# A change to a kernel

A Trainium2 kernel in raw Bass. Each change is traced through the code before it is run; then its result is given, and at the end why.

## The inputs

From the reference program:

~~~python
kernel_name = 'mk_audio_tower_d1_tok_audfeat256_r4_e8a6c9'
~~~

The reference program's inputs, by name, type and shape:

~~~text
x: float32 [128, 375, 64]
L0_tok_A_log: float32 [3, 64, 64]
L0_tok_D: float32 [3, 64]
L0_tok_W_dbc: float32 [3, 129, 64]
L0_tok_W_dt: float32 [3, 64, 1]
L0_tok_b_dt: float32 [3, 64]
L0_attn_Wq: float32 [64, 64]
L0_attn_bq: float32 [64]
L0_attn_Wk: float32 [64, 64]
L0_attn_bk: float32 [64]
L0_attn_Wv: float32 [64, 64]
L0_attn_bv: float32 [64]
L0_ffn_gate_w: float32 [64, 16]
L0_ffn_gate_b: float32 [16]
L0_ffn_w1: float32 [16, 64, 128]
L0_ffn_b1: float32 [16, 128]
L0_ffn_w2: float32 [16, 128, 64]
L0_ffn_b2: float32 [16, 64]
L0_ffn_gamma: float32 [64]
L0_ffn_beta: float32 [64]
~~~

## The kernel

This version passes the check below. Parts that the changes do not touch are left out, as marked.

~~~python
from contextlib import ExitStack
import numpy as np
import concourse.bass as bass
from concourse import mybir
F32 = mybir.dt.float32
BF16 = mybir.dt.bfloat16
ACT = mybir.ActivationFunctionType
ALU = mybir.AluOpType
AX = mybir.AxisListType
BATCH, SEQ, D, NST, LAYERS = 128, 375, 64, 64, 3
PAIRS = BATCH // 2
LEN3 = (SEQ // 2) // 2
LENS = [4 * LEN3, 2 * LEN3, LEN3]
N = 4 * LEN3
GROUPS = [PAIRS, PAIRS // 2, PAIRS // 4]
CH = 16
BANK = 512
SPLITS = 3
RUN = 31
SLOTS = RUN + 1
SECT = 3 * RUN
UNIT = 2 * SECT
BLOCKS = UNIT // RUN
HALVES = 2 * BLOCKS
UNITS = [PAIRS * N // UNIT >> i for i in range(LAYERS)]
FIRST = [sum(UNITS[:i]) for i in range(LAYERS)]
TOTAL = sum(UNITS)
KROWS = 2 * SPLITS * SPLITS
DXROWS = 2 * SPLITS
RESET = -1e4
EP, QUADS = 4, 16
AROWS = EP * KROWS
TP, PIECES = 7, 5
UROWS = TP * KROWS
EH = D // 2
EB = D // 4
MIX = 4
LOG1P = (1.0, -0.49999902, 0.33329964, -0.24954133, 0.19675933, -0.15305576,
         0.10603626, -0.05695925, 0.01985131, -0.00324399)
def ssm_stage(nc, ctx, io, mem):
    def sb(name, shape, dt=F32):
        return ctx.enter_context(nc.sbuf_tensor(name, shape, dt))
    def ps(name, shape, dt=F32):
        return ctx.enter_context(nc.psum_tensor(name, shape, dt))
    def sem(name):
        return ctx.enter_context(nc.semaphore(name))
    x0, y_dram, xd_dram = io["x"], [mem[f"y{i}"] for i in range(LAYERS)], [mem[f"xd{i}"] for i in range(LAYERS)]
    u_dram, b_dram, d_dram = mem["u_parts"], mem["b_parts"], mem["d_parts"]
    w_a = [sb(f"w_a{i}", [AROWS, QUADS, 2 * NST], BF16) for i in range(LAYERS)]
    w_z = [sb(f"w_z{i}", [128, 128]) for i in range(LAYERS)]
    w_b = [sb(f"w_b{i}", [128, 128]) for i in range(LAYERS)]
    w_c = [sb(f"w_c{i}", [128, 128]) for i in range(LAYERS)]
    bias_dt = sb("bias_dt", [128, LAYERS])
    ident = sb("ident", [128, 128])
    perm = sb("perm", [128, 128])
    w_d = [sb(f"w_d{i}", [128, 128]) for i in range(LAYERS)]
    zeros = sb("zeros", [128, EH])
    ones = sb("ones", [128, 256])
    side = sb("side", [128, 2])
    rhs_a = [sb(f"rhs_a{i}", [AROWS, EP, QUADS, UNIT], BF16) for i in range(2)]
    rhs_u = [sb(f"rhs_u{i}", [UROWS, TP, 3, PIECES, 2, D], BF16) for i in range(2)]
    lhs_b = [sb(f"lhs_b{i}", [UROWS, 3, PIECES, 2, 2 * NST], BF16) for i in range(2)]
    dec = sb("dec", [128, 3, EH, SLOTS])
    parts_b = sb("parts_b", [SECT, 2, SPLITS, 2, 2, NST], BF16)
    mix = [sb(f"mix{i}", [128, BLOCKS, MIX, MIX, 2, 2 * MIX]) for i in range(2)]
    c_pad = [sb(f"c_pad{i}", [128, BLOCKS, SLOTS]) for i in range(2)]
    psD = [ps(f"psD{i}", [128, 2 * BANK]) for i in range(2)]
    psA = [ps(f"psA{i}", [128, BANK]) for i in range(2)]
    psY = ps("psY", [128, BANK])
    psM = ps("psM", [128, BANK])
    s = {k: sem(k) for k in (
        "setup_in", "setup_v", "setup_s", "setup_g", "setup_st", "setup_w",
        "x_in0", "x_in1", "yx_in", "xt_made", "xt_used", "d_ps", "d_done", "xd_out",
        "x_ps", "x_done", "z_ps", "z_abs", "z_done", "c_ps", "c_done", "b_ps", "b_done", "u_ps", "u_done",
        "chain", "z_sq", "pair", "product", "delta", "u_made", "d_split", "b_split", "u_split", "d_out", "b_out", "u_out",
        "a_in", "u_in", "b_in", "mix_done", "dx_full", "a_full", "carry_done", "exp_done", "scan_done",
        "mixed", "evac_done", "y_out")}
    outer, ctx = ctx, ExitStack()
    apart = sb("apart", [64, SPLITS, 2, 2, NST], BF16)
    arest = sb("arest", [64, NST])
    araw = sb("araw", [64, LAYERS, NST])
    aexp = sb("aexp", [64, NST])
    w0col = sb("w0col", [128, LAYERS])
    wdt_row = sb("wdt_row", [128, LAYERS, 128])
    wb_raw = sb("wb_raw", [128, LAYERS, 128])
    wc_raw = sb("wc_raw", [128, LAYERS, 128])
    dcol = sb("dcol", [128, LAYERS])
    halves = sb("halves", [128, 128])
    mask_z = sb("mask_z", [128, 128])
    mask_n = sb("mask_n", [128, 128])
    SETUP_IN = 16 * 11
    with nc.Block() as block:
        @block.sync
        def _(sp):
            for dst, src in ((w0col, "w0"), (bias_dt, "bdt"), (wb_raw, "wb"), (wc_raw, "wc"),
                             (dcol, "dcol"),
                             (mask_z, "mask_z"), (mask_n, "mask_n"), (ident, "ident"), (halves, "halves")):
                sp.dma_start(dst[:], io[src]).then_inc(s["setup_in"], 16)
            sp.dma_start(wdt_row[:], io["wdt"].partition_broadcast(128)).then_inc(s["setup_in"], 16)
            sp.dma_start(araw[:], io["A_log"].rearrange("l e n -> e l n")).then_inc(s["setup_in"], 16)
            for i in range(LAYERS):
                sp.wait_ge(s["setup_v"], 10 * i + 10)
                a_dram = io["a_dram"][i]
                sp.dma_start(a_dram.rearrange("j b e m -> e j b m"),
                             apart[:].rearrange("e j b c n -> e j b (c n)")).then_inc(s["setup_st"], 16)
                sp.wait_ge(s["setup_st"], 16 * (i + 1))
                for k in range(EP):
                    for j in range(SPLITS):
                        r = KROWS * k + 6 * j
                        src = a_dram[j][:, QUADS * k:QUADS * k + QUADS, :].rearrange("b e m -> b (e m)")
                        for q in range(SPLITS):
                            sp.dma_start(w_a[i][r + 2 * q:r + 2 * q + 2, :, :].rearrange("r c m -> r (c m)"),
                                         src).then_inc(s["setup_w"], 16)
            sp.wait_ge(s["setup_w"], 16 * LAYERS * EP * SPLITS * SPLITS)
        @block.gpsimd
        def _(pool):
            p = nc.gpsimd
            for i in range(2):
                p.memset(rhs_a[i][:].rearrange("p k c n -> p (k c n)").bitcast(F32), 0.0).then_inc(s["setup_g"], 1)
                p.memset(rhs_u[i][:].rearrange("p t c q g n -> p (t c q g n)").bitcast(F32),
                         0.0).then_inc(s["setup_g"], 1)
                p.memset(mix[i][:], 0.0).then_inc(s["setup_g"], 1)
                p.memset(c_pad[i][:], 0.0).then_inc(s["setup_g"], 1)
            p.memset(parts_b[:].rearrange("p b j g c n -> p (b j g c n)").bitcast(F32), 0.0).then_inc(s["setup_g"], 1)
            p.memset(dec[:], 0.0).then_inc(s["setup_g"], 1)
            p.memset(zeros[:], 0.0).then_inc(s["setup_g"], 1)
            p.memset(ones[:], 1.0).then_inc(s["setup_g"], 1)
        @block.scalar
        def _(act):
            act.wait_ge(s["setup_in"], SETUP_IN)
            for i in range(LAYERS):
                if i > 0:
                    act.wait_ge(s["setup_v"], 10 * i)
                nc.scalar.activation(aexp[:], araw[:, i, :], ACT.Exp).then_inc(s["setup_s"], 1)
        @block.vector
        def _(dve):
            v = nc.vector
            done = [0]
            def step(ins):
                done[0] += 1
                ins.then_inc(s["setup_v"], 1)
                dve.wait_ge(s["setup_v"], done[0])
            v.memset(psY[:], 0.0)
            dve.wait_ge(s["setup_in"], SETUP_IN)
            for i in range(LAYERS):
# ... lines 146 to 149 left out
                step(v.tensor_scalar(arest[:], aexp[:], 1e36, -1.0, ALU.min, ALU.mult))
                for j in range(SPLITS):
                    step(v.tensor_copy(apart[:, j, 0, 0, :], arest[:]))
                    if j < SPLITS - 1:
                        step(v.tensor_tensor(arest[:], arest[:], apart[:, j, 0, 0, :], ALU.subtract))
                    else:
                        step(v.tensor_copy(apart[:, :, 1, 1, :], apart[:, :, 0, 0, :]))
                step(v.tensor_scalar(w_z[i][:], wdt_row[:, i, :], w0col[:, i:i + 1], None, ALU.mult))
                step(v.tensor_tensor(w_z[i][:], w_z[i][:], mask_z[:], ALU.mult))
            for i in range(LAYERS):
# ... lines 160 to 175 left out
    z_abs = sb("z_abs", [128, UNIT])
    z_pos = sb("z_pos", [128, UNIT])
    z_exp = sb("z_exp", [128, UNIT])
    z_sq = sb("z_sq", [128, UNIT])
    poly = sb("poly", [128, UNIT])
    delta = sb("delta", [128, UNIT])
    u = sb("u", [128, UNIT])
    parts_d = sb("parts_d", [128, SPLITS, UNIT], BF16)
    rest_b = sb("rest_b", [SECT, 2, 128])
    rest_u = sb("rest_u", [SECT, 2, 128])
    parts_u = sb("parts_u", [SECT, SPLITS, 2, 2, D], BF16)
    yev = sb("yev", [128, BLOCKS, 2, D])
    def count(g, per, c):
        layer, k = g
        return k * per + (FIRST[layer] * per + c)
    def positive(v):
        return not isinstance(v, int) or v > 0
    def units(eng, emit):
        def nth(n):
            if n < 0 or n >= TOTAL:
                return None
            layer = max(i for i in range(LAYERS) if n >= FIRST[i])
            return (layer, n - FIRST[layer])
        for layer in range(LAYERS):
            G = UNITS[layer]
            def static(k):
                n = FIRST[layer] + k
                emit(nth(n), n % 2, *(nth(n + d) for d in (-1, 1, 2, 3)))
            static(0)
            static(1)
            with eng.Fori(1, G // 2 - 2) as i:
                for j in range(2):
                    emit(*((layer, i * 2 + (j + d)) if d is not None else j for d in (0, None, -1, 1, 2, 3)))
            for k in range(G - 4, G):
                static(k)
        return nth(TOTAL - 1)
    def ahead(g, nxt, i, d):
        return (g, i + d) if i + d < HALVES else (nxt, i + d - HALVES)
    with nc.Block() as block:
        @block.sync
        def _(sp):
            def load_x(g, par):
                layer, k = g
                if layer == 0:
                    pair = x0.rearrange("a (h f) t -> (a h) f t", h=2)[bass.ds(k - par, 2), :, :]
                    src = pair.rearrange("a f t -> (a f) t")[:, par * UNIT:(par + 1) * UNIT]
                    if positive(count(g, 1, -1)):
                        sp.wait_ge(s["d_ps"], count(g, 1, -1))
                        sp.wait_ge(s["u_made"], count(g, 1, -1))
                    sp.dma_start(xf[par][:], src).then_inc(s[f"x_in{par}"], 16)
                    return
                below = (layer - 1, k * 2)
                y_src, xd_src = (d[layer - 1].rearrange("(a h) t f -> a (h t) f", h=2)[bass.ds(k, 1), :, :].rearrange(
                    "a (s t w) f -> (a t) s (w f)", s=2, w=2) for d in (y_dram, xd_dram))
                made = k + (FIRST[layer] - FIRST[1])
                if positive(made):
                    sp.wait_ge(s["xt_made"], made)
                sp.wait_ge(s["y_out"], count(below, 128, 256))
                sp.wait_ge(s["xd_out"], count(below, 16, 32))
                for c, src in enumerate((y_src, xd_src)):
                    sp.dma_start(yx[:, c, :, :, :].rearrange("t s w f -> t s (w f)"), src).then_inc(s["yx_in"], 16)
            def store_parts(g, par):
                a_loads, u_loads, split = count(g, 64, 0), count(g, 112, 0), count(g, 4, 4)
                if positive(u_loads):
                    sp.wait_ge(s["b_in"], u_loads)
                    sp.wait_ge(s["u_in"], u_loads)
                sp.wait_ge(s["b_split"], split)
                for q in range(SPLITS):
                    sp.dma_start(b_dram[par, 6 * q:6 * q + 6].rearrange("r t s m -> t r (s m)"),
                                 parts_b[:].rearrange("t b j s c n -> t (b j) (s c n)")).then_inc(s["b_out"], 16)
                if positive(a_loads):
                    sp.wait_ge(s["a_in"], a_loads)
                sp.wait_ge(s["d_split"], split)
                for j in range(SPLITS):
                    for b in range(2):
                        sp.dma_start(d_dram[par, j, :, b].rearrange("q e t -> e q t"),
                                     parts_d[b:128:2, :, :]).then_inc(s["d_out"], 16)
                sp.wait_ge(s["u_split"], split)
                for j in range(SPLITS):
                    sp.dma_start(u_dram[par, j:KROWS:SPLITS].rearrange("r t s e -> t r (s e)"),
                                 parts_u[:].rearrange("t q b s e -> t (q b) (s e)")).then_inc(s["u_out"], 16)
            def load_rhs(g, par):
                stores, d_stores = count(g, 48, 48), count(g, 96, 96)
                made = count(g, 1, 1)
                a_used, u_used = count(g, 2 * HALVES, -2 * HALVES), count(g, HALVES, -HALVES)
                sp.wait_ge(s["d_done"], made)
                sp.wait_ge(s["d_out"], d_stores)
                if positive(a_used):
                    sp.wait_ge(s["a_full"], a_used)
                for k in range(EP):
                    src = d_dram[par].rearrange("j q b c t -> (j q b) (c t)")
                    sp.dma_start(rhs_a[par][KROWS * k:KROWS * (k + 1), k, :, :].rearrange("r c t -> r (c t)"),
                                 src[:, QUADS * UNIT * k:QUADS * UNIT * (k + 1)]).then_inc(s["a_in"], 16)
                sp.wait_ge(s["b_out"], stores)
                sp.wait_ge(s["u_out"], stores)
                if positive(u_used):
                    sp.wait_ge(s["dx_full"], u_used)
                for t in range(TP):
                    n = PIECES if t < TP - 1 else 1
                    rows = slice(KROWS * t, KROWS * (t + 1))
                    src = b_dram[par].rearrange("r (c t) s m -> r c (t s m)", t=RUN)
                    sp.dma_start(lhs_b[par][rows, :, 0:n, :, :].rearrange("r c q s m -> r c (q s m)"),
                                 src[:, :, 256 * PIECES * t:256 * (PIECES * t + n)]).then_inc(s["b_in"], 16)
                    src = u_dram[par].rearrange("r (c t) s e -> r c (t s e)", t=RUN)
                    sp.dma_start(rhs_u[par][rows, t, :, 0:n, :, :].rearrange("r c q s e -> r c (q s e)"),
                                 src[:, :, 128 * PIECES * t:128 * (PIECES * t + n)]).then_inc(s["u_in"], 16)
            def store_xd(g):
                layer, k = g
                dst = xd_dram[layer][bass.ds(k, 1), :, :].rearrange("a (s t) f -> (a t) s f", s=2)
                sp.dma_start(dst, xd[:]).then_inc(s["xd_out"], 16)
            def store_y(g):
                layer, k = g
                evacs = count(g, 2, 2)
                dst = y_dram[layer][bass.ds(k, 1), :, :].rearrange("a (c t) (b e) -> (a t b) c e", t=RUN, b=2)
                sp.wait_ge(s["evac_done"], evacs)
                for t in range(MIX):
                    for h in range(2):
                        r0, r1 = (2, 8) if t == 0 and h == 0 else (0, 8)
                        row = 2 * (16 * h + MIX * t - 1)
                        sp.dma_start(dst[row + r0:row + r1],
                                     yev[32 * t + 8 * h + r0:32 * t + 8 * h + r1, :, h, :]).then_inc(s["y_out"], 16)
            def emit(g, par, before, n1, n2, n3):
                if n1 is not None:
                    store_parts(n1, 1 - par)
                if n3 is not None:
                    load_x(n3, 1 - par)
                if n1 is not None:
                    load_rhs(n1, 1 - par)
                    store_xd(n1)
                if before is not None:
                    store_y(before)
            load_x((0, 0), 0)
            load_x((0, 1), 1)
            store_parts((0, 0), 0)
            load_rhs((0, 0), 0)
            store_xd((0, 0))
            load_x((0, 2), 0)
            last = units(sp, emit)
            store_y(last)
            sp.wait_ge(s["y_out"], count(last, 128, 128))
            sp.wait_ge(s["xd_out"], count(last, 16, 16))
        @block.tensor
        def _(pe):
            mm = nc.tensor.matmul
            def compact(g, par, i):
                layer, k = g
                if i == 0 and layer > 0:
                    pe.wait_ge(s["xt_made"], k + (FIRST[layer] - FIRST[1] + 1))
                    pe.wait_ge(s["d_done"], count(g, 1, 0))
                    for h in range(2):
                        ins = mm(psM[:, h * SECT:(h + 1) * SECT], xt[:, h, :],
                                 ident[0:SECT, 0:SECT], start=True, stop=True)
                    ins.then_inc(s["x_ps"], 1)
                if i == 2:
                    if layer == 0:
                        pe.wait_ge(s[f"x_in{par}"], (k - par) * 8 + 16)
                        if positive(count(g, 1, 0)):
                            pe.wait_ge(s["d_done"], count(g, 1, 0))
                    else:
                        pe.wait_ge(s["x_done"], k + (FIRST[layer] - FIRST[1] + 1))
                    mm(psM[:, 0:UNIT], w_z[layer][:], xf[par][:], start=True, stop=True).then_inc(s["z_ps"], 1)
                if i == 4:
                    pe.wait_ge(s["z_done"], count(g, 1, 1))
                    out = psM[:, 0:BLOCKS * SLOTS].rearrange("p (c t) -> p c t", t=SLOTS)[:, :, 1:SLOTS]
                    mm(out, w_c[layer][:], xf[par][:].rearrange("p (c t) -> p c t", t=RUN),
                       start=True, stop=True).then_inc(s["c_ps"], 1)
                if i == 6:
                    pe.wait_ge(s["c_done"], count(g, 1, 1))
                    for h in range(2):
                        ins = mm(psM[0:SECT, h * 128:(h + 1) * 128], xf[par][:, h * SECT:(h + 1) * SECT],
                                 w_b[layer][:], start=True, stop=True)
                    ins.then_inc(s["b_ps"], 1)
                if i == 8:
                    pe.wait_ge(s["b_done"], count(g, 1, 1))
                    pe.wait_ge(s["u_made"], count(g, 1, 1))
                    for h in range(2):
                        ins = mm(psM[0:SECT, h * 128:(h + 1) * 128], u[:, h * SECT:(h + 1) * SECT], perm[:],
                                 start=True, stop=True)
                    ins.then_inc(s["u_ps"], 1)
                if i == 10:
                    pe.wait_ge(s["u_done"], count(g, 1, 1))
                    for h in range(2):
                        ins = mm(psM[0:SECT, h * 128:(h + 1) * 128], xf[par][:, h * SECT:(h + 1) * SECT],
                                 w_d[layer][:], start=True, stop=True)
                    ins.then_inc(s["d_ps"], 1)
            def inputs(g, par, i):
                blk, h = i // 2, i % 2
                if i == 0:
                    pe.wait_ge(s["b_in"], count(g, 112, 112))
                    pe.wait_ge(s["u_in"], count(g, 112, 112))
                if positive(count(g, HALVES, i - 1)):
                    pe.wait_ge(s["scan_done"], count(g, HALVES, i - 1))
                sec, c = blk // 3, blk % 3
                for m in range(2):
                    e0 = (2 * h + m) * EB
                    out = psD[h][:, m * BANK:(m + 1) * BANK].rearrange("p (e t) -> p t e", t=SLOTS)
                    for q in range(PIECES):
                        T = TP if q == 0 else TP - 1
                        ins = mm(out[:, 1 + q:2 + q + PIECES * (T - 1):PIECES, :],
                                 lhs_b[par][0:KROWS * T, c, q, sec, :],
                                 rhs_u[par][0:KROWS * T, 0:T, c, q, sec, e0:e0 + EB], start=True, stop=True)
                ins.then_inc(s["dx_full"], 1)
            def decays(g, par, i):
                layer, _ = g
                blk, h = i // 2, i % 2
                if i == 0:
                    pe.wait_ge(s["a_in"], count(g, 64, 64))
                for m in range(2):
                    if positive(count(g, 2 * HALVES, 2 * i + m - 1)):
# ... lines 385 to 390 left out
            def outputs(g, par, blk, part):
# ... lines 392 to 405 left out
                if part == 1:
                    ins.then_inc(s["mixed"], 1)
            def emit(g, par, before, n1, n2, n3):
                for i in range(HALVES):
                    to, j = ahead(g, n1, i, 1)
                    if to is not None:
                        inputs(to, par if to is g else 1 - par, j)
                    to, j = ahead(g, n1, i, 2)
                    if to is not None:
                        decays(to, par if to is g else 1 - par, j)
                    if i >= 2:
                        outputs(g, par, i // 2 - 1, i % 2)
                    elif before is not None:
                        outputs(before, 1 - par, BLOCKS - 1, i)
                    if n2 is not None:
                        compact(n2, par, i)
            for k in range(2):
                for i in range(HALVES):
                    compact((0, k), k, i)
            inputs((0, 0), 0, 0)
            decays((0, 0), 0, 0)
# ... lines 427 to 431 left out
        def _(act):
            a = nc.scalar.activation
            def compact(g, par, i):
                layer, k = g
                b = bias_dt[:, layer:layer + 1]
                if i == 1 and layer > 0:
                    act.wait_ge(s["x_ps"], k + (FIRST[layer] - FIRST[1] + 1))
                    act.wait_ge(s["d_ps"], count(g, 1, -1))
                    act.wait_ge(s["u_made"], count(g, 1, -1))
                    a(xf[par][:], psM[:, 0:UNIT], ACT.Copy).then_inc(s["x_done"], 1)
                if i == 3:
                    act.wait_ge(s["z_ps"], count(g, 1, 1))
                    if positive(count(g, 1, 0)):
                        act.wait_ge(s["delta"], count(g, 1, 0))
                    a(z_abs[:], psM[:, 0:UNIT], ACT.Abs, bias=b).then_inc(s["z_abs"], 1)
                    a(z_pos[:], psM[:, 0:UNIT], ACT.Relu, bias=b).then_inc(s["z_done"], 1)
                    act.wait_ge(s["z_abs"], count(g, 2, 1))
                    a(z_exp[:], z_abs[:], ACT.Exp, scale=-1.0).then_inc(s["z_abs"], 1)
                if i == 5:
                    act.wait_ge(s["c_ps"], count(g, 1, 1))
                    if positive(count(g, 4, -4)):
                        act.wait_ge(s["mix_done"], count(g, 4, -4))
                    src = psM[:, 0:BLOCKS * SLOTS].rearrange("p (c t) -> p c t", t=SLOTS)[:, :, 1:SLOTS]
                    a(c_pad[par][:, :, 1:SLOTS], src, ACT.Copy).then_inc(s["c_done"], 1)
                if i == 7:
                    act.wait_ge(s["b_ps"], count(g, 1, 1))
                    if positive(count(g, 4, 0)):
                        act.wait_ge(s["b_split"], count(g, 4, 0))
                    a(rest_b[:].rearrange("t s m -> t (s m)"), psM[0:SECT, 0:256], ACT.Copy).then_inc(s["b_done"], 1)
                if i == 9:
                    act.wait_ge(s["u_ps"], count(g, 1, 1))
                    if positive(count(g, 4, 0)):
                        act.wait_ge(s["u_split"], count(g, 4, 0))
                    a(rest_u[:].rearrange("t s m -> t (s m)"), psM[0:SECT, 0:256], ACT.Copy).then_inc(s["u_done"], 1)
                if i == 11:
                    act.wait_ge(s["d_ps"], count(g, 1, 1))
                    if positive(count(g, 16, 0)):
                        act.wait_ge(s["xd_out"], count(g, 16, 0))
                    a(xd[:].rearrange("t s m -> t (s m)"), psM[0:SECT, 0:256], ACT.Copy).then_inc(s["d_done"], 1)
            def carry(g, par, i):
                layer, _ = g
                blk, h = i // 2, i % 2
                act.wait_ge(s["dx_full"], count(g, HALVES, i + 1))
                if positive(count(g, HALVES, i - 1)):
                    act.wait_ge(s["scan_done"], count(g, HALVES, i - 1))
                begins = blk == 0 and (layer > 0 or par == 0) or blk == 3 and layer == 2
                src = zeros[:] if begins else hst[:, (blk - 1) % 3, h * EH:(h + 1) * EH, RUN]
                dst = psD[h][:].rearrange("p (e t) -> p e t", t=SLOTS)[:, :, 0]
                a(dst, src, ACT.Copy).then_inc(s["carry_done"], 1)
            def decay(g, i):
                for m in range(2):
                    act.wait_ge(s["a_full"], count(g, 2 * HALVES, 2 * i + m + 1))
                    if m == 0 and positive(count(g, HALVES, i - 2)):
                        act.wait_ge(s["scan_done"], count(g, HALVES, i - 2))
                    a(dec[:, i % 3, m * EB:(m + 1) * EB, 1:SLOTS],
                      psA[m][:, 0:EB * RUN].rearrange("p (e t) -> p e t", t=RUN), ACT.Exp).then_inc(s["exp_done"], 1)
            def evac(g, half):
                act.wait_ge(s["mixed"], count(g, BLOCKS, 3 * half + 3))
                if half == 0 and positive(count(g, 128, 0)):
                    act.wait_ge(s["y_out"], count(g, 128, 0))
                a(yev[:, 3 * half:3 * half + 3, :, :].rearrange("p c h e -> p (c h e)"), psY[:, 0:384],
                  ACT.Copy).then_inc(s["evac_done"], 1)
            def emit(g, par, before, n1, n2, n3):
                for i in range(HALVES):
                    to, j = ahead(g, n1, i, 1)
                    if to is not None:
                        carry(to, par if to is g else 1 - par, j)
                    to, j = ahead(g, n1, i, 2)
                    if to is not None:
                        decay(to, j)
                    if i == 2 and before is not None:
                        evac(before, 1)
                    if i == 8:
                        evac(g, 0)
                    if n2 is not None:
                        compact(n2, par, i)
            for k in range(2):
                for i in range(HALVES):
                    compact((0, k), k, i)
            carry((0, 0), 0, 0)
            decay((0, 0), 0)
# ... lines 513 to 516 left out
        def _(dve):
            def scan(g, i):
                blk, h = i // 2, i % 2
                if h == 0 and positive(count(g, BLOCKS, blk - 2)):
                    dve.wait_ge(s["mixed"], count(g, BLOCKS, blk - 2))
                dve.wait_ge(s["exp_done"], count(g, 2 * HALVES, 2 * i + 2))
                dve.wait_ge(s["carry_done"], count(g, HALVES, i + 1))
                nc.vector.tensor_tensor_scan(
                    hst[:, blk % 3, h * EH:(h + 1) * EH, :].rearrange("p e t -> p (e t)"),
                    dec[:, i % 3, :, :].rearrange("p e t -> p (e t)"), psD[h][:],
                    0.0, ALU.mult, ALU.add).then_inc(s["scan_done"], 1)
            def emit(g, par, before, n1, n2, n3):
                for i in range(HALVES):
                    scan(g, i)
            units(dve, emit)
        @block.gpsimd
        def _(pool):
            p = nc.gpsimd
            POLY = 6
            made = {}
            def chained(g):
                def then(ins):
                    made["chain"] += 1
                    ins.then_inc(s["chain"], 1)
                    pool.wait_ge(s["chain"], count(g, POLY, made["chain"]))
                return then
            def combine(g):
                layer, k = g
                if layer == 0:
                    return
                n = FIRST[layer] - FIRST[1]
                pool.wait_ge(s["yx_in"], k * 32 + (n * 32 + 32))
                if positive(k + n):
                    pool.wait_ge(s["x_ps"], k + n)
                p.tensor_tensor(yx[:, 0, :, :, :], yx[:, 0, :, :, :], yx[:, 1, :, :, :],
                                ALU.add).then_inc(s["xt_used"], 1)
                pool.wait_ge(s["xt_used"], k + (n + 1))
                even, odd = (yx[:, 0, :, w, :].rearrange("t s (b e) -> t s b e", b=2) for w in range(2))
                p.tensor_tensor(xt[:].rearrange("t s (e b) -> t s b e", b=2), even, odd,
                                ALU.add).then_inc(s["xt_made"], 1)
            def mixers(g, par):
                pool.wait_ge(s["c_done"], count(g, 1, 1))
                if positive(count(g, BLOCKS, -BLOCKS)):
                    pool.wait_ge(s["mixed"], count(g, BLOCKS, -BLOCKS))
                for h in range(2):
                    src = c_pad[par][:, :, 16 * h:16 * h + 16].rearrange("p c (t r) -> p c t r", r=MIX)
                    for b in range(2):
                        at = mix[par][:, :, 0, 0, h, b:b + 1]
                        dst = bass.AP(tensor=at.tensor, offset=at.offset,
                                      ap=[at.ap[0], at.ap[1], [16 * MIX, MIX], [18, MIX]])
                        on = side[:, b:b + 1].unsqueeze(2).unsqueeze(3).to_broadcast([128, BLOCKS, MIX, MIX])
                        p.tensor_tensor(dst, src, on, ALU.mult).then_inc(s["mix_done"], 1)
            def step_size(g, par):
                layer, k = g
                made["chain"] = 0
                then = chained(g)
                pool.wait_ge(s["z_abs"], count(g, 2, 2))
                p.tensor_tensor(z_sq[:], z_exp[:], z_exp[:], ALU.mult).then_inc(s["z_sq"], 1)
                then(p.tensor_scalar(poly[:], z_exp[:], LOG1P[9], LOG1P[8], ALU.mult, ALU.add))
                pool.wait_ge(s["z_sq"], count(g, 1, 1))
                for k in (6, 4, 2, 0):
                    p.tensor_tensor(poly[:], poly[:], z_sq[:], ALU.mult).then_inc(s["product"], 1)
                    p.tensor_scalar(z_abs[:], z_exp[:], LOG1P[k + 1], LOG1P[k], ALU.mult, ALU.add
                                    ).then_inc(s["pair"], 1)
                    pool.wait_ge(s["product"], count(g, 4, 4 - k // 2))
                    pool.wait_ge(s["pair"], count(g, 4, 4 - k // 2))
                    then(p.tensor_tensor(poly[:], poly[:], z_abs[:], ALU.add))
                then(p.tensor_tensor(poly[:], poly[:], z_exp[:], ALU.mult))
                pool.wait_ge(s["z_done"], count(g, 1, 1))
                if positive(count(g, 4, 0)):
                    pool.wait_ge(s["d_split"], count(g, 4, 0))
                    pool.wait_ge(s["u_ps"], count(g, 1, 0))
                p.tensor_tensor(delta[:], poly[:], z_pos[:], ALU.add).then_inc(s["delta"], 1)
                if layer == 0:
                    pool.wait_ge(s[f"x_in{par}"], (k - par) * 8 + 16)
                else:
                    pool.wait_ge(s["x_done"], k + (FIRST[layer] - FIRST[1] + 1))
                pool.wait_ge(s["delta"], count(g, 1, 1))
                p.tensor_tensor(u[:], delta[:], xf[par][:], ALU.mult).then_inc(s["u_made"], 1)
            def split(g, arrived, split_done, stored, stores, rest, one, part):
                pool.wait_ge(s[arrived], count(g, 1, 1))
                if positive(count(g, stores, 0)):
                    pool.wait_ge(s[stored], count(g, stores, 0))
                p.tensor_tensor(part(0), rest, one, ALU.mult).then_inc(s[split_done], 1)
                pool.wait_ge(s[split_done], count(g, 4, 1))
                p.tensor_tensor(rest, rest, part(0), ALU.subtract).then_inc(s[split_done], 1)
                pool.wait_ge(s[split_done], count(g, 4, 2))
                p.tensor_tensor(part(1), rest, one, ALU.mult).then_inc(s[split_done], 1)
                pool.wait_ge(s[split_done], count(g, 4, 3))
                p.tensor_tensor(part(2), rest, part(1), ALU.subtract).then_inc(s[split_done], 1)
            one_t = ones[0:SECT, :].rearrange("t (b s e) -> t b s e", b=2, s=2)
            def split_d(g):
                split(g, "u_made", "d_split", "d_out", 96, delta[:], ones[:, 0:UNIT], lambda j: parts_d[:, j, :])
            def split_b(g):
                def part(j):
                    at = parts_b[:, 0, j, :, 0, :]
                    return bass.AP(tensor=at.tensor, offset=at.offset,
                                   ap=[at.ap[0], [SPLITS * 4 * NST + NST, 2], at.ap[1], at.ap[2]])
                split(g, "b_done", "b_split", "b_out", 48, rest_b[:].rearrange("t s (b n) -> t b s n", b=2), one_t, part)
            def split_u(g):
                split(g, "u_done", "u_split", "u_out", 48, rest_u[:].rearrange("t s (b e) -> t b s e", b=2), one_t,
                      lambda q: parts_u[:, q, :, :, :])
            def compact(g, par):
                step_size(g, par)
                split_d(g)
                split_b(g)
                split_u(g)
            def emit(g, par, before, n1, n2, n3):
                if n1 is not None:
                    mixers(n1, 1 - par)
                if n2 is not None:
                    compact(n2, par)
                if n3 is not None:
                    combine(n3)
            for k in range(2):
                compact((0, k), k)
            mixers((0, 0), 0)
            units(pool, emit)
LT = LEN3
GP = 4
SEQS = 2 * GP
E_FFN, F_FFN = 16, 128
EPS = 1e-5
STEPS = E_FFN
def attention_ffn_stage(nc, io, mem, out):
    with ExitStack() as ctx:
        def sb(name, shape, dt=F32):
            return ctx.enter_context(nc.sbuf_tensor(name, shape, dt))
        def ps(name, shape, dt=F32):
            return ctx.enter_context(nc.psum_tensor(name, shape, dt))
        sems = {}
        def sem(name):
            if name not in sems:
                sems[name] = ctx.enter_context(nc.semaphore("f_" + name))
            return sems[name]
        w = {n: sb("f_" + n, list(io[n].shape)) for n in (
            "wq_t", "wk_t", "wv_t", "gate_t", "bq_c", "bk_c", "w1_t", "b1_t", "w2_t", "b2_t", "ident", "halves",
            "halves_g", "halves_b", "order")}
        rows = {n: sb("f_" + n, [LT, io[n].shape[1]]) for n in ("bv_r", "gateb_r", "gamma_r", "beta_r")}
        eps_c = sb("f_eps", [128, 1])
        feat = sb("f_feat", [LT, 2, GP, 128])
        hid = sb("f_hid", [LT, 2, GP, D])
        cen = sb("f_cen", [LT, SEQS, D])
        sq = sb("f_sq", [LT, SEQS, D])
        stat = sb("f_stat", [LT, 4, SEQS])
        xn = sb("f_xn", [LT, GP, 2, D])
        xn2 = [sb(f"f_xn2_{i}", [LT, GP, 2, D]) for i in range(2)]
        xn2_t = [sb(f"f_xn2_t{i}", [128, N]) for i in range(2)]
        xn_t = sb("f_xn_t", [128, N])
        q_t = sb("f_q_t", [128, N])
        k_t = sb("f_k_t", [128, N])
        val = sb("f_val", [LT, GP, 2, D])
        peak = sb("f_peak", [LT, 2, GP])
        prob = sb("f_prob", [LT, 2, GP, LT])
        prob_t = sb("f_prob_t", [LT, 2, N])
        den = sb("f_den", [LT, 2, 2, GP])
        att = sb("f_att", [LT, 2, GP, D])
        hid2 = [sb(f"f_hid2_{i}", [LT, 2, GP, D]) for i in range(2)]
        start = [sb(f"f_start{i}", [LT, SEQS, D]) for i in range(2)]
        logit = sb("f_logit", [LT, SEQS, E_FFN])
        pick = sb("f_pick", [LT, 2, SEQS, E_FFN])
        code = sb("f_code", [LT, SEQS, E_FFN])
        top = sb("f_top", [LT, 6, SEQS])
        gates = [sb(f"f_gates{i}", [LT, SEQS, E_FFN]) for i in range(2)]
        fin_n = sb("f_fin_n", [LT, SEQS, D])
        fin_a = sb("f_fin_a", [LT, SEQS, D])
        gates_t = sb("f_gates_t", [2 * E_FFN, N])
        hidden = sb("f_hidden", [128, 2, 2, N])
        scaled = sb("f_scaled", [LT, 2, SEQS, D])
        acc = [sb(f"f_acc{i}", [LT, SEQS, D]) for i in range(2)]
        res = sb("f_res", [LT, 2, GP, D])
        fin_c = sb("f_fin_c", [LT, SEQS, D])
        fin_s = sb("f_fin_s", [LT, 4, SEQS])
        pT = ps("f_pT", [128, BANK])
        pB = ps("f_pB", [128, BANK])
        pH = ps("f_pH", [128, 2, BANK])
        pF = [ps(f"f_pF{i}", [128, BANK]) for i in range(2)]
        pE = ps("f_pE", [128, BANK])
# ... lines 695 to 697 left out
            def _(sp):
                for n, tile in {**w, **rows}.items():
                    src = io[n] if n in w else io[n].partition_broadcast(LT).rearrange("p a c -> p (a c)")
                    sp.dma_start(tile[:], src).then_inc(sem("weights"), 16)
                sp.wait_ge(sem("weights"), 16 * (len(w) + len(rows)))
            @block.vector
            def _(dve):
                nc.vector.memset(eps_c[:], EPS).then_inc(sem("eps"), 1)
                dve.wait_ge(sem("weights"), 16 * (len(w) + len(rows)))
                for n in ("wq_t", "wk_t", "wv_t"):
                    nc.vector.tensor_tensor(w[n][:], w[n][:], w["halves"][:], ALU.mult).then_inc(sem("masked"), 1)
                nc.vector.tensor_tensor(w["gate_t"][:], w["gate_t"][:], w["halves_g"][:],
                                        ALU.mult).then_inc(sem("masked"), 1)
                nc.vector.tensor_tensor(w["b2_t"][:], w["b2_t"][:], w["halves_b"][:],
                                        ALU.mult).then_inc(sem("masked"), 1)
        def positive(v):
            return not isinstance(v, int) or v > 0
        def pipeline(eng, attend, expert, finish):
            last = (PAIRS // GP) - 1
            for st in range(STEPS):
                attend(0, 0, st)
            def group(before, k, par, nxt):
                for x in range(E_FFN):
                    expert(k, par, x)
                    if nxt is not None:
                        attend(nxt, 1 - par, x)
                    if before is not None:
                        finish(before, 1 - par, x)
            group(None, 0, 0, 1)
            group(0, 1, 1, 2)
            with eng.Fori(1, (PAIRS // GP) // 2 - 1) as i:
                for par in range(2):
                    group(i * 2 + (par - 1), i * 2 + par, par, i * 2 + (par + 1))
            group(last - 2, last - 1, 0, last)
            group(last - 1, last, 1, None)
            for st in range(STEPS):
                finish(last, 1, st)
        def wide(ap, n):
            return ap.unsqueeze(3).to_broadcast([LT, ap.shape[1], ap.shape[2], n])
        def nothing(*_):
            pass
        with nc.Block() as block:
            @block.sync
            def _(sp):
                def attend(k, par, st):
                    if st == 0:
                        y_src, xd_src = (d.rearrange("(a h) (g t) f -> a (h g) t f", h=GP // 2, g=2)[
                            bass.ds(k, 1), :, :, :].rearrange("a g t f -> (a t) g f") for d in (mem["y2"], mem["xd2"]))
                        if positive(k):
                            sp.wait_ge(sem("attend_step"), k * 31 - 30)
                        for c, src in enumerate((y_src, xd_src)):
                            sp.dma_start(feat[:, c, :, :], src).then_inc(sem("feat"), 16)
                def finish(k, par, st):
                    if st == 7:
                        dst = out[bass.ds(k * SEQS, SEQS), :, :].rearrange("(g b) l e -> b l g e", b=2)
                        sp.wait_ge(sem("res"), k + 1)
                        for b in range(2):
                            sp.dma_start(dst[b], res[:, b, :, :]).then_inc(sem("stored"), 16)
# ... lines 756 to 761 left out
                def to_features(src):
                    for g in range(GP):
                        ins = tr(pB[:, g * LT:(g + 1) * LT], src[:, g, :, :].rearrange("p b e -> p (b e)"),
                                 ident[0:LT, 0:LT])
                    return ins
# ... lines 767 to 823 left out
                def first(k, par, x):
                    if positive(k * E_FFN + x):
                        pe.wait_ge(sem("hidden"), k * E_FFN + x)
                    if x == 0:
                        pe.wait_ge(sem("xn2_t"), k + 1)
                    for b in range(2):
                        ins = mm(pH[:, b, 0:N], w["w1_t"][64 * b:64 * b + 64, x, :],
                                 xn2_t[par][64 * b:64 * b + 64, :], start=True, stop=True)
                    ins.then_inc(sem("hidden_ps"), 1)
# ... lines 833 to 851 left out
                def rstd(k, which, st):
                    act.wait_ge(sem("var" + which), k + 1)
                    a(st[:, 3, :], st[:, 1, :], ACT.Ln, bias=eps_c[0:LT, :]).then_inc(sem("log" + which), 1)
                    act.wait_ge(sem("log" + which), k + 1)
                    a(st[:, 2, :], st[:, 3, :], ACT.Exp, scale=-0.5).then_inc(sem("rstd" + which), 1)
                def attend(k, par, st):
                    if st == 2:
                        rstd(k, "1", stat)
                    if st == 7:
                        act.wait_ge(sem("shifted"), k * 2 + 2)
                        a(prob[:], prob[:], ACT.Exp, scale=float(D) ** -0.5).then_inc(sem("prob"), 1)
                    if st == 10:
                        rstd(k, "2", stat)
                    if st == 13:
                        act.wait_ge(sem("gap"), k + 1)
                        a(top[:, 4, :], top[:, 2, :], ACT.Exp).then_inc(sem("ratio"), 1)
                def expert(k, par, x):
                    act.wait_ge(sem("hidden_ps"), k * E_FFN + (x + 1))
                    if positive(k * E_FFN + (x - 1)):
                        act.wait_ge(sem("expert_ps"), k * E_FFN + (x - 1))
                    a(hidden[:, x % 2, :, :], pH[:, :, 0:N], ACT.Relu, bias=w["b1_t"][:, x:x + 1]
                      ).then_inc(sem("hidden"), 1)
                def finish(k, par, st):
                    if st == 6:
                        rstd(k, "3", fin_s)
                pipeline(act, attend, expert, finish)
            @block.vector
            def _(dve):
                v = nc.vector
                ATTEND_STEPS, FINISH_STEPS = 31, 6
                made = {}
                def chained(name, k, per):
                    def then(ins):
                        made[name] += 1
                        ins.then_inc(sem(name), 1)
                        dve.wait_ge(sem(name), k * per + made[name])
                    return then
                def norm_sums(then, which, rows_in, centred, st):
                    mean = st[:, 0, :].unsqueeze(2).to_broadcast([LT, SEQS, D])
                    then(v.tensor_reduce(st[:, 0, :], rows_in, AX.X, ALU.add))
                    then(v.scalar_tensor_tensor(centred[:], mean, -1.0 / D, rows_in, ALU.mult, ALU.add))
                    then(v.scalar_tensor_tensor(sq[:], centred[:], 1.0 / D, centred[:], ALU.mult, ALU.mult))
                    v.tensor_reduce(st[:, 1, :], sq[:], AX.X, ALU.add).then_inc(sem("var" + which), 1)
                def normed(k, which, dst):
                    dve.wait_ge(sem("rstd" + which), k + 1)
                    return v.tensor_tensor(dst.rearrange("p g b e -> p b g e"),
                                           cen[:].rearrange("p (b g) e -> p b g e", b=2),
                                           wide(stat[:, 2, :].rearrange("p (b g) -> p b g", b=2), D), ALU.mult)
                def over(ap):
                    return ap.unsqueeze(2).to_broadcast([LT, SEQS, E_FFN])
                def attend(k, par, st):
# ... lines 903 to 916 left out
                    if st == 4:
                        dve.wait_ge(sem("qk_ps"), k + 1)
                        v.tensor_scalar(q_t[:], pT[:, 0:N], w["bq_c"][:, 0:1], None, ALU.add).then_inc(sem("qk"), 1)
                        v.tensor_scalar(k_t[:], pG[:, 0:N], w["bk_c"][:, 0:1], None, ALU.add).then_inc(sem("qk"), 1)
                        dve.wait_ge(sem("v_ps"), k + 1)
                        v.tensor_tensor(val[:].rearrange("p g b e -> p g (b e)"),
# ... lines 923 to 952 left out
                    if st == 12:
# ... lines 954 to 957 left out
                        for i in range(2):
# ... lines 959 to 963 left out
                            if i == 0:
                                then(v.tensor_scalar(code[:], pick[:, 0, :, :], -3e38, None, ALU.mult))
                                then(v.tensor_tensor(lg, lg, code[:], ALU.add))
                        v.tensor_tensor(top[:, 2, :], top[:, 1, :], top[:, 0, :], ALU.subtract
                                        ).then_inc(sem("gap"), 1)
                    if st == 13:
                        dve.wait_ge(sem("ratio"), k + 1)
                        then(v.tensor_scalar(top[:, 5, :], top[:, 4, :], 1.0, None, ALU.add))
                        then(v.reciprocal(top[:, 2, :], top[:, 5, :]))
                        then(v.tensor_tensor(top[:, 3, :], top[:, 4, :], top[:, 2, :], ALU.mult))
# ... lines 974 to 985 left out
                def expert(k, par, x):
                    dve.wait_ge(sem("expert_ps"), k * E_FFN + (x + 1))
                    if x == 0:
                        dve.wait_ge(sem("gates"), k + 1)
                    if positive(k * E_FFN + (x - 1)):
                        dve.wait_ge(sem("summed"), k * E_FFN + (x - 1))
                    v.tensor_tensor(scaled[:, x % 2, :, :], pF[x % 2][0:LT, :].rearrange("p (j e) -> p j e", j=SEQS),
                                    gates[par][:, :, x:x + 1].to_broadcast([LT, SEQS, D]),
                                    ALU.mult).then_inc(sem("scaled"), 1)
# ... lines 995 to 1016 left out
            @block.gpsimd
            def _(pool):
                def expert(k, par, x):
                    if x == 0:
                        pool.wait_ge(sem("start"), k + 1)
                    pool.wait_ge(sem("scaled"), k * E_FFN + (x + 1))
                    if positive(k * E_FFN + x):
                        pool.wait_ge(sem("summed"), k * E_FFN + x)
                    nc.gpsimd.tensor_tensor(acc[par][:], start[par][:] if x == 0 else acc[par][:],
                                            scaled[:, x % 2, :, :], ALU.add).then_inc(sem("summed"), 1)
                pipeline(pool, nothing, expert, nothing)
def tower(nc, io, out):
    mem = {}
    scratch = [(f"{n}{i}", [UNITS[i], UNIT, 128], F32) for n in ("y", "xd") for i in range(LAYERS)]
    for name, shape, dt in (*scratch, ("u_parts", [2, KROWS, SECT, 2, D], BF16),
                            ("b_parts", [2, KROWS, SECT, 2, 2 * NST], BF16),
                            ("d_parts", [2, SPLITS, SPLITS, 2, D, UNIT], BF16)):
        mem[name] = nc.dram_tensor(f"{name}_mem", shape, dt).ap()
    with ExitStack() as ctx:
        ssm_stage(nc, ctx, io, mem)
    attention_ffn_stage(nc, io, mem, out)
def _layouts(inputs):
# ... lines 1039 to 1044 left out
    got = {
# ... lines 1046 to 1049 left out
        "wdt": inputs["L0_tok_W_dt"][:, channel, 0], "A_log": inputs["L0_tok_A_log"],
        "bq_c": inputs["L0_attn_bq"][state][:, None], "bk_c": inputs["L0_attn_bk"][state][:, None],
        "bv_r": inputs["L0_attn_bv"][state][None], "gateb_r": inputs["L0_ffn_gate_b"][np.arange(32) % 16][None],
        "gamma_r": inputs["L0_ffn_gamma"][None], "beta_r": inputs["L0_ffn_beta"][None],
        "gate_t": inputs["L0_ffn_gate_w"][state][:, np.arange(32) % 16],
        "w1_t": inputs["L0_ffn_w1"].transpose(1, 0, 2)[state], "b1_t": inputs["L0_ffn_b1"].T,
# ... lines 1056 to 1065 left out
    got["order"] = np.tile(np.arange(16, 0, -1, dtype=f32), (128, 1))
# ... lines 1067 to 1074 left out
    got["ones_dx"] = ones_dx
    got["ones_row"] = np.ones((1, D * 2 * NST), bf16)
    reset = np.zeros((LAYERS, CH, 4, N), bf16)
    for i, length in enumerate(LENS):
# ... lines 1079 to 1081 left out
def kernel(**inputs):
# ... lines 1083 to 1086 left out
    for name, a in _layouts({k: np.asarray(v) for k, v in inputs.items()}).items():
        a = np.ascontiguousarray(a)
        arrays[f"in_{name}_dram"] = a
        io[name] = nc.dram_tensor(f"in_{name}_dram", a.shape, mybir.dt.from_np(a.dtype), kind="ExternalInput").ap()
    for name, shape, dt in (("x2", [PAIRS, 128, N // 2], F32), ("x3", [PAIRS, 128, N // 4], F32),
                            ("y3", [GROUPS[-1], 128, N], F32), ("a_dram", [LAYERS, SPLITS, 2, D, 2 * NST], BF16),
                            ("parts_dram", [2, 2 * SPLITS, 2, CH, 4, N], BF16)):
        io[name] = nc.dram_tensor(f"{name}_dram", shape, dt).ap()
    out = nc.dram_tensor("out_dram", [BATCH, LEN3, D], F32, kind="ExternalOutput").ap()
# ... lines 1096 to 1099 left out
~~~

## The check

Each version is built for the chip and then run in the instruction-level simulator with its race detector on. The run must end, and the outputs must be finite and agree with the reference within bounds. A version can fail by a data race, a semaphore race, a deadlock, NaN or inf, wrong values, a read of memory that it has not written, or a refusal by the build. The simulator fills memory that was never written with NaN and refuses most reads of bytes that still belong to an earlier tile.

## Change 1, to the kernel above

~~~diff
--- before.py
+++ after.py
@@ -234,26 +234,6 @@
                 sp.wait_ge(s["xd_out"], count(below, 16, 32))
                 for c, src in enumerate((y_src, xd_src)):
                     sp.dma_start(yx[:, c, :, :, :].rearrange("t s w f -> t s (w f)"), src).then_inc(s["yx_in"], 16)
-            def store_parts(g, par):
-                a_loads, u_loads, split = count(g, 64, 0), count(g, 112, 0), count(g, 4, 4)
-                if positive(u_loads):
-                    sp.wait_ge(s["b_in"], u_loads)
-                    sp.wait_ge(s["u_in"], u_loads)
-                sp.wait_ge(s["b_split"], split)
-                for q in range(SPLITS):
-                    sp.dma_start(b_dram[par, 6 * q:6 * q + 6].rearrange("r t s m -> t r (s m)"),
-                                 parts_b[:].rearrange("t b j s c n -> t (b j) (s c n)")).then_inc(s["b_out"], 16)
-                if positive(a_loads):
-                    sp.wait_ge(s["a_in"], a_loads)
-                sp.wait_ge(s["d_split"], split)
-                for j in range(SPLITS):
-                    for b in range(2):
-                        sp.dma_start(d_dram[par, j, :, b].rearrange("q e t -> e q t"),
-                                     parts_d[b:128:2, :, :]).then_inc(s["d_out"], 16)
-                sp.wait_ge(s["u_split"], split)
-                for j in range(SPLITS):
-                    sp.dma_start(u_dram[par, j:KROWS:SPLITS].rearrange("r t s e -> t r (s e)"),
-                                 parts_u[:].rearrange("t q b s e -> t (q b) (s e)")).then_inc(s["u_out"], 16)
             def load_rhs(g, par):
                 stores, d_stores = count(g, 48, 48), count(g, 96, 96)
                 made = count(g, 1, 1)
@@ -295,8 +275,6 @@
                         sp.dma_start(dst[row + r0:row + r1],
                                      yev[32 * t + 8 * h + r0:32 * t + 8 * h + r1, :, h, :]).then_inc(s["y_out"], 16)
             def emit(g, par, before, n1, n2, n3):
-                if n1 is not None:
-                    store_parts(n1, 1 - par)
                 if n3 is not None:
                     load_x(n3, 1 - par)
                 if n1 is not None:
@@ -306,7 +284,6 @@
                     store_y(before)
             load_x((0, 0), 0)
             load_x((0, 1), 1)
-            store_parts((0, 0), 0)
             load_rhs((0, 0), 0)
             store_xd((0, 0))
             load_x((0, 2), 0)
@@ -604,6 +581,26 @@
                 p.tensor_tensor(part(1), rest, one, ALU.mult).then_inc(s[split_done], 1)
                 pool.wait_ge(s[split_done], count(g, 4, 3))
                 p.tensor_tensor(part(2), rest, part(1), ALU.subtract).then_inc(s[split_done], 1)
+            def store_parts(g, par):
+                a_loads, u_loads, split = count(g, 64, 0), count(g, 112, 0), count(g, 4, 4)
+                if positive(u_loads):
+                    pool.wait_ge(s["b_in"], u_loads)
+                    pool.wait_ge(s["u_in"], u_loads)
+                pool.wait_ge(s["b_split"], split)
+                for q in range(SPLITS):
+                    p.dma_start(b_dram[par, 6 * q:6 * q + 6].rearrange("r t s m -> t r (s m)"),
+                                 parts_b[:].rearrange("t b j s c n -> t (b j) (s c n)")).then_inc(s["b_out"], 16)
+                if positive(a_loads):
+                    pool.wait_ge(s["a_in"], a_loads)
+                pool.wait_ge(s["d_split"], split)
+                for j in range(SPLITS):
+                    for b in range(2):
+                        p.dma_start(d_dram[par, j, :, b].rearrange("q e t -> e q t"),
+                                     parts_d[b:128:2, :, :]).then_inc(s["d_out"], 16)
+                pool.wait_ge(s["u_split"], split)
+                for j in range(SPLITS):
+                    p.dma_start(u_dram[par, j:KROWS:SPLITS].rearrange("r t s e -> t r (s e)"),
+                                 parts_u[:].rearrange("t q b s e -> t (q b) (s e)")).then_inc(s["u_out"], 16)
             one_t = ones[0:SECT, :].rearrange("t (b s e) -> t b s e", b=2, s=2)
             def split_d(g):
                 split(g, "u_made", "d_split", "d_out", 96, delta[:], ones[:, 0:UNIT], lambda j: parts_d[:, j, :])
@@ -623,6 +620,7 @@
                 split_u(g)
             def emit(g, par, before, n1, n2, n3):
                 if n1 is not None:
+                    store_parts(n1, 1 - par)
                     mixers(n1, 1 - par)
                 if n2 is not None:
                     compact(n2, par)
@@ -630,6 +628,7 @@
                     combine(n3)
             for k in range(2):
                 compact((0, k), k)
+            store_parts((0, 0), 0)
             mixers((0, 0), 0)
             units(pool, emit)
 LT = LEN3
~~~

### Trace

1. The diff, hunk by hunk.
 - Sync block: the definition of `store_parts` goes. It touched `b_dram`, `d_dram`, `u_dram`, `parts_b`, `parts_d`, `parts_u`, waited on `b_in`, `u_in`, `a_in`, `b_split`, `d_split`, `u_split`, and incremented `b_out`, `d_out`, `u_out`.
 - Sync `emit`: the call `store_parts(n1, 1 - par)` goes.
 - Sync prologue: the call `store_parts((0, 0), 0)`, between `load_x((0, 1), 1)` and `load_rhs((0, 0), 0)`, goes.
 - GpSimd block: the same function appears with `pool.wait_ge` and `p.dma_start`.
 - GpSimd `emit`: `store_parts(n1, 1 - par)` comes before `mixers(n1, 1 - par)`.
 - GpSimd prologue: `store_parts((0, 0), 0)` comes after `for k in range(2): compact((0, k), k)`.

2. Constants. `LEN3` = 93, `N` = 372, `UNIT` = 186, `BLOCKS` = 6, `HALVES` = 12, `UNITS` = [128, 64, 32], `FIRST` = [0, 128, 192]. `count(g, per, c)` is `k * per + FIRST[layer] * per + c`, so `count((0,0), 96, 0)` = 0 and `count((0,1), 96, 0)` = 96.

3. Are the moved DMAs legal on the GpSimd queue? The operands are SBUF and DRAM, bf16 to bf16, with no transpose. The Trainium skill's page "DMA: Bandwidth & Descriptors" lets plain DMAs issue from GpSimd, and the increments are 16. SBUF partitions come from dim 0 in each view: `"t b j s c n -> t (b j) (s c n)"` over 93 partitions, `parts_d[b:128:2, :, :]` over 64, and `parts_u` over 93. The b store has 93 * 6 = 558 runs of 512 bytes; a d store has 64 * 3 = 192 runs of 372 bytes. Names used: `b_dram`, `d_dram` and `u_dram` are defined in the enclosing function, and `p` is `nc.gpsimd` in that block. No refusal shows here.

4. Counts produced per unit. b: 3 DMAs give 48. d: 3 * 2 give 96. u: 3 give 48. These match `stores = count(g, 48, 48)` and `d_stores = count(g, 96, 96)` in `load_rhs`. After the edit the only increments of `d_out` are those on the GpSimd queue.

5. GpSimd prologue, first trip, `compact((0, 0), 0)`. `step_size` waits for `z_abs` >= 2. PE gives `z_ps` after `x_in0` >= 16, from `load_x((0, 0), 0)`, which has no earlier wait since `count(g,1,-1)` = -1. ACT then raises `z_abs` twice. `positive(count(g, 4, 0))` is false, so `delta` and then `u_made` = 1 follow. `split_d` has `positive(count(g, 96, 0))` = positive(0), false, so no wait on `d_out`, and `d_split` reaches 4. `split_b` waits for `b_done` >= 1. PE gives `b_ps` after `z_done` and `c_done`; ACT's c copy has `count(g, 4, -4)` = -4, no wait. `split_u` waits for `u_done` >= 1, which needs `u_made` >= 1, already there. `b_split` = `u_split` = 4. The first trip finishes.

6. Can the other engines feed the second trip? PE raises `d_ps` = 1, and ACT's `i == 11` branch for (0, 0) has `count(g, 16, 0)` = 0, so `d_done` = 1. PE's z matmul for (0, 1) needs `x_in1` >= 16 and `d_done` >= 1. Both `load_x((0, 0), 0)` and `load_x((0, 1), 1)` carry no positive wait: `count((0,1), 1, -1)` = 0. ACT's `i == 3` waits for `delta` >= 1, present. So `z_abs` reaches 4 and `z_done` reaches 2.

7. GpSimd prologue, second trip, `compact((0, 1), 1)`. Inside `step_size` the loop `for k in (6, 4, 2, 0)` leaves `k` at 0, so the later wait on `x_in1` is for (0 - 1) * 8 + 16 = 8, not 16. Does this open a race on `xf[1]`? The preceding `pool.wait_ge(s["z_done"], count(g, 1, 1))` follows PE's matmul, which itself waited for 16, so the load has fully landed. That doubt is closed. The waits `d_split` >= 4 and `u_ps` >= 1 are met by the first trip. `delta` and `u_made` reach 2.

8. Next is `split_d((0, 1))`. It runs `split(g, "u_made", "d_split", "d_out", 96, ...)`. `u_made` >= 2 holds. Then comes `if positive(count(g, stores, 0)): pool.wait_ge(s[stored], count(g, stores, 0))`, that is `d_out` >= 96. Who brings it to 96? Only `store_parts((0, 0), 0)`, and that call now stands after the whole `for k in range(2)` loop, in the same GpSimd instruction stream. GpSimd must pass this wait before it reaches the six d stores that would satisfy it.

9. Could another queue supply those increments? Sync previously issued `store_parts((0, 0), 0)` independently of GpSimd, needing only `d_split` >= 4. Now Sync goes to `load_rhs((0, 0), 0)`: `sp.wait_ge(s["d_done"], 1)` passes, then `sp.wait_ge(s["d_out"], 96)` stops. Sync never reaches `store_xd((0, 0))`, so `xd_out` stays 0. PE and ACT can advance a little on (0, 1), but ACT's `i == 11` waits for `xd_out` >= 16. None of them touches `d_out`. `d_out` therefore stays at 0 and the cycle is closed on GpSimd alone.

10. Does anything worse happen before the stop? No GpSimd DMA has been issued, so `parts_b`, `parts_d`, `parts_u` and the DRAM buffers have no new accesses. `split_d` stops before overwriting `parts_d`. PSUM accesses keep their former waits. No race precedes the stop.

11. Middle trip, for completeness. In `emit` with k = 10, `store_parts((0, 11))` comes before `compact((0, 12))`, whose `split_d` waits for `d_out` >= 1152 = 12 * 96; stores 0 to 11 are issued by then. The steady loop has the right order; only the prologue does not. In the last `emit`, `n1` and `n2` are None, so nothing is stored or split. Layer changes use the same continuous `count`.

12. Left-out parts of `decays`, `outputs` and the later stage do not increment `d_out` as far as printed, and the engine that must make progress is already stopped. The GpSimd prologue waits on its own later stores on every schedule. Forecast: the run does not end; GpSimd waits at `d_out` >= 96 and Sync at the same value.

Verdict before the run: it deadlocks (chance of passing: 2 in 100).

### Result

The version deadlocked.

~~~text
DeadlockException: Deadlock detected!
simulate(): machine quiescent with 18 timeline(s) still parked — deadlock:
  core 0 I-11413: parked on SemWait { wait: SyncWait { sync_type: semaphore, id: 113, ant_name: Some("xd_out"), wait_mode: sem_ge_imm, wait_value: Some(16), wait_reg: None }, receive_overhead_ns: 8 }
  core 0 I-15014: parked on SemWait { wait: SyncWait { sync_type: semaphore, id: 144, ant_name: Some("exp_done"), wait_mode: sem_ge_imm, wait_value: Some(2), wait_reg: None }, receive_overhead_ns: 11 }
  core 0 I-16545: parked on SemWait { wait: SyncWait { sync_type: semaphore, id: 134, ant_name: Some("d_out"), wait_mode: sem_ge_imm, wait_value: Some(96), wait_reg: None }, receive_overhead_ns: 35 }
[cut]
~~~

## Trying a fix

Step 8 found this fault. The printed `d_out` >= 96 is its value, shared by GpSimd and Sync; `xd_out` >= 16 is ACT's `i == 11` wait and `exp_done` >= 2 the first scan's. The message is cut. The first store must stand between the two prologue `compact` calls.

~~~diff
--- before.py
+++ after.py
@@ -627,7 +627,7 @@
                 if n3 is not None:
                     combine(n3)
-            for k in range(2):
-                compact((0, k), k)
+            compact((0, 0), 0)
             store_parts((0, 0), 0)
+            compact((0, 1), 1)
             mixers((0, 0), 0)
             units(pool, emit)
~~~

The six d stores need only `d_split` >= 4, so `d_out` reaches 96 before `split_d((0, 1))` waits. Sync then loads, and `store_xd` frees ACT. In `emit`, the store of `n1` already precedes `compact(n2)`, and its waits on `b_in`, `u_in` and `a_in` concern loads already enabled. Counts and DRAM reuse waits are unchanged. What remains is a simulator limit on the GpSimd queue that the early stop hid, which weighs little. Chance of passing: 88 in 100.

The patched version passed the check.

The pass confirms that moving the first store cures the fault; the patched version was not run on a chip. All stores stay on GpSimd; the second `compact` now stands behind the issue of twelve. Two words go too far: "must stand between", since a place inside the second `compact`, before `split_d`, would also do, and "need only `d_split` >= 4", since the wait on `b_split` comes first in the stream. The patch also does not make `d_out` reach 96 before `split_d((0, 1))` waits: it puts the issue of the stores before that wait, which may still hold GpSimd until they complete.

## Why change 1 failed

A wait earlier in one stream cannot be met by an increment that only that stream issues later. The rule comes from the code; the message shows the value waited for, but does not name the engine. Before the change Sync issued the stores from a separate stream, needing only the splits of the first unit. A chip would hang too, because each engine has one instruction stream; this is not run.

The trace in hindsight. The forecast was right. Steps 8 and 9 decided it. Step 8 holds. In step 9 the closed cycle holds, but the clause that Sync issued `store_parts((0, 0), 0)` independently of GpSimd, needing only `d_split` >= 4, is false: the function also waits for `b_split` and `u_split`, and GpSimd raises all three. Sync only did not depend on GpSimd passing the second `compact`. Recounted, 48, 96 and 48 increments per unit, 558 and 192 runs, 8 in step 7 and 1152 in step 11 hold as well. Step 12 leans on left-out lines, though the printed lines already close the cycle. Step 11's claim that the steady loop is well ordered is supported by the patched version, which leaves `emit` unchanged and passes.

To carry over. When DMA issues move from one queue into another engine's stream, check in the prologue as well as the loop that each wait in that stream on their completion semaphores comes after the issues that it needs.
